# A change to a kernel

A Trainium2 kernel in raw Bass. Each change is traced through the code before it is run; then its result is given, and at the end why.

## The inputs

From the reference program:

~~~python
kernel_name = 'mk_gnn_ffn_d4_gnn_r32_24a8f5'
~~~

The reference program's inputs, by name, type and shape:

~~~text
x: float32 [3125, 256]
src: int32 [50000]
dst: int32 [50000]
edge_attr_64: float32 [50000, 64]
L0_gnn_W_fc: float32 [256, 256]
L0_gnn_W_e: float32 [64, 256]
L0_gnn_attn_h: float32 [8, 32]
L0_gnn_attn_e: float32 [8, 32]
L0_gnn_attn_t: float32 [8, 32]
L0_gnn_bias: float32 [8, 32]
L0_ffn_Wr: float32 [256, 8]
L0_ffn_br: float32 [8]
L0_ffn_W1: float32 [8, 256, 256]
L0_ffn_b1: float32 [8, 256]
L0_ffn_g1: float32 [8, 256]
L0_ffn_be1: float32 [8, 256]
L0_ffn_m1: float32 [8, 256]
L0_ffn_v1: float32 [8, 256]
L0_ffn_W2: float32 [8, 256, 256]
L0_ffn_b2: float32 [8, 256]
L0_ffn_g2: float32 [8, 256]
L0_ffn_be2: float32 [8, 256]
L0_ffn_m2: float32 [8, 256]
L0_ffn_v2: float32 [8, 256]
L0_ffn_Wo: float32 [8, 256, 256]
L0_ffn_bo: float32 [8, 256]
L1_gnn_Wq: float32 [256, 256]
L1_gnn_bq: float32 [256]
L1_gnn_Wk: float32 [256, 256]
L1_gnn_bk: float32 [256]
L1_gnn_Wv: float32 [256, 256]
L1_gnn_bv: float32 [256]
L1_gnn_Ws: float32 [256, 256]
L1_gnn_bs: float32 [256]
L1_gnn_Wl: float32 [3, 256, 256]
L1_gnn_bl: float32 [3, 256]
L1_gnn_Wr: float32 [3, 256, 256]
L1_gnn_gamma: float32 [3, 256]
L1_gnn_beta: float32 [3, 256]
L1_gnn_alpha_res: float32 []
L1_ffn_Wg: float32 [256, 8]
L1_ffn_bg: float32 [8]
L1_ffn_bias: float32 [8]
L1_ffn_W1: float32 [8, 256, 512]
L1_ffn_b1: float32 [8, 512]
L1_ffn_W2: float32 [8, 512, 256]
L1_ffn_b2: float32 [8, 256]
L2_gnn_W: float32 [256, 256]
L2_gnn_att_src: float32 [4, 64]
L2_gnn_att_dst: float32 [4, 64]
L2_gnn_bias: float32 [256]
L2_ffn_router_w: float32 [8, 256]
L2_ffn_w1: float32 [8, 256, 256]
L2_ffn_b1: float32 [8, 256]
L2_ffn_w2: float32 [8, 256, 256]
L2_ffn_b2: float32 [8, 256]
L3_gnn_W_in: float32 [256, 256]
L3_gnn_b_in: float32 [256]
L3_gnn_W_u0: float32 [320, 256]
L3_gnn_b_u0: float32 [256]
L3_gnn_W_u1: float32 [320, 256]
L3_gnn_b_u1: float32 [256]
L3_gnn_W_ro: float32 [256, 256]
L3_gnn_b_ro: float32 [256]
L3_ffn_W_fx: float32 [256, 512]
L3_ffn_b_fx: float32 [512]
L3_ffn_W_x: float32 [256, 512]
L3_ffn_b_x: float32 [512]
L3_ffn_W_slice: float32 [64, 64]
L3_ffn_b_slice: float32 [64]
L3_ffn_W_q: float32 [64, 64]
L3_ffn_W_k: float32 [64, 64]
L3_ffn_W_v: float32 [64, 64]
L3_ffn_W_out: float32 [512, 256]
L3_ffn_b_out: float32 [256]
L3_ffn_temperature: float32 [1, 8, 1, 1]
~~~

## The kernel

This version passes the check below. Parts that the changes do not touch are left out, as marked.

~~~python
from contextlib import ExitStack
import numpy as np
import concourse.bass as bass
from concourse import mybir
ALU = mybir.AluOpType
ACT = mybir.ActivationFunctionType
F32 = mybir.dt.float32
F32R = mybir.dt.float32r
BF16 = mybir.dt.bfloat16
I32 = mybir.dt.int32
U32 = mybir.dt.uint32
AX_X = mybir.AxisListType.X
ds = bass.ds
P = 128
# ... lines 15 to 18 left out
D = 256
KD = D // P
EA = 64
STEPS = 416
# ... lines 23 to 35 left out
W = 16
Q = 4
# ... lines 38 to 43 left out
LOOPS = STEPS // W
# ... lines 45 to 48 left out
assert STEPS % W == 0 and W == 4 * Q
class Order:
    def __init__(self, eng, sem, start=0):
        self.eng, self.sem, self.at = eng, sem, start
# ... lines 53 to 66 left out
    def sem(self, name):
        s = self.nc.alloc_semaphore(name + "_" + str(self.nc.next_id()))
        self.sems.append(s)
        return s
    def sb(self, name, shape, dt):
        return self.ctx.enter_context(self.nc.sbuf_tensor(name + "_" + str(self.nc.next_id()), shape, dt))
    def ps(self, name, shape, dt=F32):
# ... lines 74 to 83 left out
        sb, ps, sem = ph.sb, ph.ps, ph.sem
# ... lines 85 to 93 left out
        rows = sb("rows", [P, 2, NT], F32)
# ... lines 95 to 110 left out
        loaded, consts, counted, summed, done, own, stored, gown = (
            sem(x) for x in ("loaded", "consts", "counted", "summed", "done", "own", "stored", "gown"))
# ... lines 113 to 183 left out
def slot_tables(nc, g):
    with Phase(nc) as ph:
        sb, ps, sem = ph.sb, ph.ps, ph.sem
# ... lines 187 to 204 left out
        with nc.Block() as block:
            @block.gpsimd
            def _(pool):
                for q in range(GROUPS):
                    nc.gpsimd.indirect_dma_start(
                        out=ids_i[:, q, :, :].rearrange("p c l -> p (c l)"), out_offset=None, in_=g.ins["ids"],
# ... lines 211 to 285 left out
class Pairs:
    def __init__(self, nc, ph, g):
        sb, sem = ph.sb, ph.sem
        self.nc, self.g = nc, g
        self.src_i, self.dst_i, self.lo_i, self.tile_i = (sb(n, [ER, EC], I32) for n in ("src_i", "dst_i", "lo_i", "tile_i"))
        self.src, self.dst, self.lo, self.tile, self.row, self.first, self.part = (
            sb(n, [ER, EC], F32) for n in ("src", "dst", "lo", "tile", "row", "first", "part"))
        self.ends_i, self.ends = sb("ends_i", [P, 2, ROWS], I32), sb("ends", [P, 2, ROWS], F32)
        self.same = sb("same", [P, ROWS], BF16)
        self.loaded, self.own, self.cleared, self.xin, self.rows_in, self.ends_in, self.flagged, self.same_out = (
            sem(x) for x in ("loaded", "own", "cleared", "xin", "rows_in", "ends_in", "flagged", "same_out"))
    def load_x(self, sp):
        sp.dma_start(self.g.x[:], tile_rows(self.g.ins["x_in"])).then_inc(self.xin, 16)
    def load(self, sp):
# ... lines 300 to 302 left out
        sp.wait_ge(self.cleared, 1)
# ... lines 304 to 312 left out
    def clear(self, v):
        v.memset(self.g.head_i[:], -1).then_inc(self.cleared, 1)
# ... lines 315 to 317 left out
        src, dst, lo, tile, row, first, part = self.src, self.dst, self.lo, self.tile, self.row, self.first, self.part
# ... lines 319 to 343 left out
def put_counts(nc, g, pool, lo, hi):
    if lo == 0:
        pool.wait_ge(g.filled, 16 * (NT + 1) * CH)
    for j in range(lo, hi):
        if j and j % BK == 0:
            pool.wait_ge(g.put, 16 * j)
        nc.gpsimd.indirect_dma_start(
            out=g.counts, out_offset=bass.IndirectOffsetOnAxis(ap=g.put_at[:, j:j + 1], axis=0),
# ... lines 352 to 361 left out
def node_rows(nc, g, srcs, w_drams, cols, bias, sinks, ln=False, xn=None, xt=None, relu_add=None, heads=None, puts=(0, 0), early=(), feed=None,
              pairs=None, route=None):
    S = len(srcs)
# ... lines 365 to 369 left out
    with Phase(nc) as ph:
        sb, ps, sem = ph.sb, ph.ps, ph.sem
        w = sb("w", [P, S, KD, max(cols, 8)], F32)
        brow = sb("brow", [P, max(cols, 8)], F32)
        rows = sb("rows", [P, 2 * CH, D], F32) if ln and xn is None else None
# ... lines 375 to 383 left out
        w_in, own, rows_set, var_set, std_set, turned, taken, multiplied, summed, evacuated, stored = (sem(x) for x in (
            "w_in", "own", "rows_set", "var_set", "std_set", "turned", "taken", "multiplied", "summed", "evacuated", "stored"))
# ... lines 386 to 389 left out
        weighed = sb("weighed", [P, KD, D], F32) if per_head else None
        loads = 16 * (len(w_drams) + (1 if bias is not None else 0))
        stores = [(res, table) for _, _, res, table in sinks if table is not None]
# ... lines 393 to 400 left out
        with nc.Block() as block:
# ... lines 402 to 414 left out
            def _(sp):
# ... lines 416 to 427 left out
                for i in range(NT // CH if stores else 0):
                    sp.wait_ge(evacuated, i * CH + CH)
                    for res, table in stores:
                        sp.dma_start(tile_rows(table[i * TOK:(i + 1) * TOK, :]), res[:, i * CH:(i + 1) * CH, :]).then_inc(stored, 16)
# ... lines 432 to 438 left out
            def _(dve):
# ... lines 440 to 471 left out
                def fold(q):
                    for k in range(KD):
                        o.then(v.tensor_tensor(weighed[:, k, :], w[:, 0, k, 0:D], head_rows[q][:], ALU.mult))
                    o.wait()
                    for k in range(KD):
                        o.then(v.tensor_reduce(w[:, 0, k, w_cols + q * HN:w_cols + (q + 1) * HN],
                                               weighed[:, k, :].rearrange("p (h d) -> p h d", h=HN), AX_X, ALU.add))
# ... lines 479 to 565 left out
            def _(act):
                a = nc.scalar
                def take(n):
                    act.wait_ge(turned, n + 1)
                    if xt is not None:
                        a.activation(xt[:, :, n * P:(n + 1) * P], ps_t[:, n % 4, 0:K * P].rearrange("p (k n) -> p k n", k=K),
                                     ACT.Copy).then_inc(taken, 1)
                    else:
                        if n >= 4:
                            act.wait_ge(multiplied, n - 3)
                        a.activation(rows_t[:, n % 4, :, :].rearrange("p q n -> p (q n)"), ps_t[:, n % 4, 0:K * P],
                                     ACT.Copy).then_inc(taken, 1)
# ... lines 578 to 584 left out
                for n in range(NT):
# ... lines 586 to 589 left out
                    if by_act and cols:
                        act.wait_ge(multiplied, n + 1)
                        for c0, c1, res, _ in sinks:
                            ins = a.activation(res[:, n, :], ps_o[:, (n % DEPTH) * NB + c0 // 512, c0 % 512:c0 % 512 + c1 - c0], ACT.Copy)
# ... lines 594 to 601 left out
class Ring:
    def __init__(self, nc, ph, g, name, width):
        self.nc, self.g = nc, g
        self.rows = ph.sb(f"{name}_rows", [P, W, width], F32)
        self.got = [ph.sem(f"{name}_got{b}") for b in range(Q)]
    def program(self, pool, table, used, at, kept=None):
        for n in range(STEPS // Q):
# ... lines 609 to 612 left out
            for j in range(Q):
                self.nc.gpsimd.indirect_dma_start(
                    out=self.rows[:, (n % Q) * Q + j, :], out_offset=None, in_=table,
                    in_offset=bass.IndirectOffsetOnAxis(ap=self.g.src_a[:, n * Q + j:n * Q + j + 1], axis=0)
                ).then_inc(self.got[n % Q], 16)
def edge_sum(nc, g, table, acc, extra, heads=0):
    X = extra.shape[2] if extra is not None else 0
    C = D + X
    with Phase(nc) as ph:
        sb, ps, sem = ph.sb, ph.ps, ph.sem
        ring = Ring(nc, ph, g, "edge", D)
        odd = sb("odd", [P, NT, C], F32)
        sel = sb("sel", [P, 2, Q, P], F32)
# ... lines 626 to 628 left out
        zeroed, sel_set, extra_set, msg_set, summed, added, far_set = (sem(x) for x in (
            "zeroed", "sel_set", "extra_set", "msg_set", "summed", "added", "far_set"))
        share = 16 if table is None else 64
        with nc.Block() as block:
            @block.gpsimd
            def _(pool):
                if table is not None:
                    ring.program(pool, table, summed, lambda n: n * Q + Q + 8)
                for n in range(STEPS // Q if table is None else 0):
                    b = n % Q
                    pool.wait_ge(ring.got[b], (n // Q) * share + share)
# ... lines 640 to 646 left out
            def _(sp):
                for n in range(STEPS // Q if table is None else 0):
# ... lines 649 to 651 left out
                    sp.dma_start(ring.rows[:, b * Q:(b + 1) * Q, :].rearrange("p j d -> p (j d)"), g.slot_rows[n]
                                 ).then_inc(ring.got[b], 16)
            @block.vector
            def _(dve):
# ... lines 656 to 659 left out
                dve.sem_inc(added, 8)
                def prepare(i, b):
                    at = ds(i * W + b * Q, Q)
                    v.tensor_tensor(sel[:, b % 2, :, :], g.lane[:].unsqueeze(1).broadcast_to([P, Q, P]),
                                    g.loc_a[:, at].unsqueeze(2).broadcast_to([P, Q, P]), ALU.is_equal).then_inc(sel_set, 1)
                def add(i, b):
                    tiles = loaded(nc, mybir.EngineType.DVE, g.tile_row, i * W + b * Q, Q, NT - 1)
                    for j in range(Q):
                        n = b * Q + j
                        dve.wait_ge(summed, i * W + n + 9)
                        dve.wait_ge(added, i * W + n + 7)
                        to = (odd if j % 2 else acc)[:, ds(tiles[j], 1), 0:C].rearrange("p a c -> p (a c)")
                        v.tensor_tensor(to, to, ps_a[:, n % 8, 0:C], ALU.add).then_inc(added, 1)
# ... lines 673 to 685 left out
                dve.wait_ge(added, STEPS + 8)
                v.tensor_tensor(acc[:, :, 0:C], acc[:, :, 0:C], odd[:], ALU.add).then_inc(zeroed, 1)
            @block.scalar
            def _(act):
                def measure(n):
                    if n >= 2:
                        act.wait_ge(sel_set, n - 1)
# ... lines 693 to 696 left out
                if X:
                    measure(0)
                    for n in range(STEPS // Q):
# ... lines 700 to 702 left out
                        nc.scalar.activation(msg[:, n % 2, :, D:C], extra[:, n * Q:n * Q + Q, :], ACT.Copy).then_inc(extra_set, 1)
                        act.wait_ge(far_set, n + 1)
                        nc.scalar.activation(sel[:, n % 2, :, :], far[:, n % 2, :, :], ACT.Relu, scale=-1.0, bias=1.0).then_inc(sel_set, 1)
            @block.tensor
            def _(pe):
                pe.sem_inc(summed, 8)
                with nc.tensor.Fori(0, LOOPS) as i:
                    for b in range(Q):
                        pe.wait_ge(sel_set, i * Q + b + 1)
# ... lines 712 to 714 left out
                        else:
                            pe.wait_ge(ring.got[b], i * share + share)
                        for j in range(Q):
                            n = b * Q + j
                            rhs = msg[:, b % 2, j, :] if X else ring.rows[:, n, :]
                            pe.wait_ge(added, i * W + n + 1)
                            nc.tensor.matmul(ps_a[:, n % 8, 0:C], sel[:, b % 2, j, :], rhs, start=True, stop=True).then_inc(summed, 1)
def edge_logits(nc, g, table, width, node_cols, logits, value0, key0, second=None, attr_w=None, dot_scale=None, pairs=False):
    DEEP = 4
    C = node_cols.shape[2]
    H = logits.shape[2]
    with Phase(nc) as ph:
        sb, ps, sem = ph.sb, ph.ps, ph.sem
# ... lines 728 to 730 left out
        att = sb("att", [EA, W, P], F32) if attr_w is not None else None
        total = sb("total", [P, 2, Q, H], F32)
        prod = sb("prod", [P, Q, D], F32) if dot_scale else None
# ... lines 734 to 737 left out
        sel_set, made, read, own, merged, dumped = (sem(x) for x in ("sel_set", "made", "read", "own", "merged", "dumped"))
# ... lines 739 to 742 left out
        def product(b, j):
            if C > P:
                return ps_b[:, b % DEEP, j // 2, (j % 2) * 256:(j % 2) * 256 + C]
            return ps_b[:, b % DEEP, 0, j * P:j * P + C]
        with nc.Block() as block:
            @block.gpsimd
            def _(pool):
# ... lines 750 to 752 left out
                ring.program(pool, table, read, lambda n: n + DEEP + 1, kept)
            @block.sync
            def _(sp):
                with nc.sync.Fori(0, LOOPS) as i:
                    for b in range(Q):
                        sp.wait_ge(sel_set, i * Q + b + 1)
                        sp.dma_start(locs[:, b, :], g.loc_slots[ds(i * (W * P) + b * GP, GP)].partition_broadcast(P)
                                     ).then_inc(locs_in[b], 16)
                        if attr_w is not None:
                            rows = loaded(nc, mybir.EngineType.SP, g.row_row, i * W + b * Q, Q, ROWS - 1)
# ... lines 763 to 767 left out
            def _(act):
                for n in range(STEPS // Q):
                    b = n % Q
                    act.wait_ge(ring.got[b], (n // Q) * 64 + 64)
# ... lines 772 to 780 left out
            def _(dve):
                v = nc.vector
                dve.sem_inc(sel_set, 4)
                dve.sem_inc(read, DEEP)
                o = Order(dve, merged)
                def select(n):
                    b = n % Q
                    dve.wait_ge(locs_in[b], (n // Q) * 16 + 16)
                    v.tensor_scalar(sel_t[:, b % DEEP, :, :].rearrange("p j e -> p (j e)"), locs[:, b, :],
                                    g.pidx[:], None, ALU.is_equal).then_inc(sel_set, 1)
                def combine(n):
# ... lines 792 to 794 left out
                    dve.wait_ge(ring.got[b], (n // Q) * 64 + 64)
                    if dot_scale:
                        for j in range(Q):
                            ins = v.tensor_tensor_reduce(prod[:, j, :], ring.rows[:, b * Q + j, key0:key0 + D], product(b, j),
# ... lines 799 to 801 left out
                        v.tensor_copy(at, total[:, b % 2, :, :]).then_inc(read, 1)
                    else:
# ... lines 804 to 809 left out
                        v.scalar_tensor_tensor(at, total[:, b % 2, :, :], 0.2, total[:, b % 2, :, :], ALU.mult, ALU.max
                                               ).then_inc(read, 1)
# ... lines 812 to 853 left out
            def _(pe):
                pe.sem_inc(made, 4)
                with nc.tensor.Fori(0, LOOPS) as i:
                    for b in range(Q):
                        tiles = loaded(nc, mybir.EngineType.PE, g.tile_row, i * W + b * Q, Q, NT - 1)
                        pe.wait_ge(sel_set, i * Q + b + 5)
                        pe.wait_ge(read, i * Q + b + 1)
                        if attr_w is not None:
                            pe.wait_ge(att_in[b], i * 64 + 64)
                        for j in range(Q):
                            ins = nc.tensor.matmul(product(b, j), sel_t[:, b % DEEP, j, :],
                                                   node_cols[:, ds(tiles[j], 1), :].rearrange("p a c -> p (a c)"),
                                                   start=True, stop=attr_w is None)
                            if attr_w is not None:
                                ins = nc.tensor.matmul(product(b, j), att[:, b * Q + j, :], attr_w, start=False, stop=True)
                        ins.then_inc(made, 1)
def attend(nc, g, table, q, acc, scale):
    CS, LAG = W, 7
    V, NG, NCH = LAG + 2, STEPS // Q, STEPS // CS
# ... lines 873 to 884 stand in the diff
        far = sb("far", [P, 2, Q, P], F32)
        first = sb("first", [P, STEPS], F32)
        shrink = sb("shrink", [P, STEPS], F32)
        lower = sb("lower", [P, 2, CS], F32)
        cut = sb("cut", [CS, NCH, P], BF16)
        whole = sb("whole", [CS, NCH], F32)
        passing = sb("passing", [1, STEPS], F32)
        ends = sb("ends", [1, STEPS + 1], F32)
        tops = sb("tops", [CS, 2, P], F32)
        start = sb("start", [CS, 2], F32)
        drop = sb("drop", [CS, 2], F32)
        ones = sb("ones", [1, P], F32)
# ... lines 897 to 907 stand in the diff
            return ps_q[:, n % 2, j // 2, (j % 2) * D:(j % 2 + 1) * D]
        def turn_of(i):
            c, r = i // Q - 1, i % Q
            return (c, r) if 0 <= c < NCH else (c, -1)
        with nc.Block() as block:
# ... lines 913 to 925 stand in the diff
            def _(sp):
                sp.dma_start(cut[:], g.cut_slots[0:SLOTS].rearrange("(c r l) -> r c l", r=CS, l=P)).then_inc(cut_in, 16)
                for n in range(NG):
                    b = n % Q
                    if n >= Q:
                        sp.wait_ge(sel_set, n - Q + 1)
                    sp.dma_start(locs[:, b, :], g.loc_slots[n * GP:(n + 1) * GP].partition_broadcast(P)).then_inc(locs_in[b], 16)
# ... lines 933 to 944 stand in the diff
                    a.activation(ex[:, 0, at], lower[:, c % 2, :], ACT.Exp)
                    a.activation(ex[:, 1, at], ps_c[:, 192:192 + CS], ACT.Exp).then_inc(raised, 1)
                    act.wait_ge(raised, c + 1)
                    a.activation(less[:, at], ex[:, 0, at], ACT.Copy, scale=-1.0).then_inc(flipped, 1)
                def measure(m):
                    if m >= 2:
                        act.wait_ge(weighed, m - 1)
# ... lines 952 to 955 left out
                def weigh(m):
                    act.wait_ge(far_set, m + 1)
                    act.wait_ge(flipped, m // Q + 1)
                    if m >= 2:
                        act.wait_ge(summed, (m - 1) * Q)
                    for j in range(Q):
                        s = m * Q + j
                        ins = a.activation(sel[:, m % 2, j, :], far[:, m % 2, j, :], ACT.Relu,
# ... lines 964 to 971 stand in the diff
                    if 0 <= m < NG:
                        weigh(m)
                    c, r = turn_of(i)
                    if r == 2:
                        exponents(c)
            @block.vector
            def _(dve):
                v = nc.vector
                def select(n):
                    b = n % Q
                    dve.wait_ge(locs_in[b], (n // Q) * 16 + 16)
# ... lines 983 to 993 stand in the diff
                def add(k, tile):
                    dve.wait_ge(shrunk, 2 * (k // CS) + 2)
                    dve.wait_ge(added, k)
                    dve.wait_ge(summed, k + 1)
                    to = acc[:, ds(tile, 1), 0:C].rearrange("p a c -> p (a c)")
                    v.scalar_tensor_tensor(to, to, shrink[:, k:k + 1], ps_s[:, k % 3, 0:C], ALU.mult, ALU.add).then_inc(added, 1)
# ... lines 1000 to 1023 left out
                        dve.wait_ge(raised, c - 1)
                    v.tensor_tensor(lower[:, c % 2, :], lg[:, c * CS:(c + 1) * CS], ps_c[:, 176:176 + CS], ALU.subtract).then_inc(lowered, 1)
                def rescale(c):
                    at = slice(c * CS, (c + 1) * CS)
                    dve.wait_ge(raised, c + 1)
                    v.scalar_tensor_tensor(shrink[:, at], ex[:, 1, at], -1.0, first[:, at], ALU.add, ALU.mult).then_inc(shrunk, 1)
                    dve.wait_ge(shrunk, 2 * c + 1)
# ... lines 1031 to 1037 stand in the diff
                select(0)
                select(1)
                dve.wait_ge(spread, 1)
                v.tensor_copy(passing[:], ps_s[0:1, 0, 0:STEPS]).then_inc(kept, 1)
                v.tensor_scalar(first[:], ps_s[:, 1, 0:STEPS], g.pidx[:], None, ALU.is_equal).then_inc(placed, 1)
                dve.wait_ge(cleared, 4)
                dve.wait_ge(kept, 1)
                dve.wait_ge(placed, 1)
                tiles = [None, None]
                for i in range(NG + LAG + 1):
                    if i < NG:
                        dve.wait_ge(made, i + 1)
                        if i + 2 < NG:
                            select(i + 2)
                    m = i - LAG
                    if 0 <= m < NG:
                        tiles = [tiles[1], loaded(nc, mybir.EngineType.DVE, g.tile_row, m * Q, Q, NT - 1)]
                    elif m == NG:
                        tiles = [tiles[1], None]
                    c, r = turn_of(i)
                    for j in range(Q):
                        if i < NG:
# ... lines 1060 to 1074 left out
            def _(pe):
                t = nc.tensor
                def score(n, j, tile):
                    if j == 0:
                        pe.wait_ge(sel_set, n + 1)
                        if n >= 2:
                            pe.wait_ge(read, n - 1)
                    ins = t.matmul(product(n, j), sel_t[:, n % 2, j, :], q[:, ds(tile, 1), :].rearrange("p a c -> p (a c)"),
                                   start=True, stop=True)
                    if j == Q - 1:
                        ins.then_inc(made, 1)
                def total(m, j):
# ... lines 1087 to 1096 stand in the diff
                        pe.wait_ge(raised, c)
                    t.transpose(ps_c[0:CS, 0:P], lg[:, c * CS:(c + 1) * CS], g.ident[:]).then_inc(turned, 1)
                def turn_peaks(c):
                    pe.wait_ge(chained, 3 * c + 1)
                    t.transpose(ps_c[0:1, P:P + CS], tops[:, c % 2, P - 1:P], g.ident[0:CS, 0:CS]).then_inc(turned, 1)
                def turn_carries(c):
                    pe.wait_ge(chained, 3 * c + 2)
# ... lines 1104 to 1112 left out
                for c in range(NCH):
                    t.transpose(ps_s[0:1, 0, c * CS:(c + 1) * CS], whole[:, c:c + 1], g.ident[0:CS, 0:CS])
                pe.wait_ge(cleared, 4)
                t.matmul(ps_s[:, 1, 0:STEPS], ones[:], g.loc_a[0:1, :], start=True, stop=True).then_inc(spread, 1)
# ... lines 1117 to 1119 left out
                for i in range(NG + LAG):
                    m = i - LAG
                    if i + 1 < NG:
# ... lines 1123 to 1127 left out
                    for j in range(Q):
                        if i + 1 < NG:
                            score(i + 1, j, tiles[j])
                        if 0 <= m < NG:
# ... lines 1132 to 1140 left out
class Late:
    def __init__(self, nc, ph, g):
        self.nc, self.g = nc, g
        self.rows = ph.sb("late_rows", [P, W, D], F32)
        self.got = [ph.sem(f"late_got{b}") for b in range(Q)]
        self.kept = [ph.sem(f"late_kept{b}") for b in range(Q)]
    def gather(self, pool, n):
# ... lines 1148 to 1150 left out
        for j in range(Q):
            self.nc.gpsimd.indirect_dma_start(
                out=self.rows[:, b * Q + j, :], out_offset=None, in_=self.g.tab,
                in_offset=bass.IndirectOffsetOnAxis(ap=self.g.src_a[:, n * Q + j:n * Q + j + 1], axis=0)
            ).then_inc(self.got[b], 16)
    def store(self, sp, n):
        b = n % Q
        sp.wait_ge(self.got[b], 64 * (n // Q) + 64)
        sp.dma_start(self.g.slot_rows[n], self.rows[:, b * Q:(b + 1) * Q, :].rearrange("p j d -> p (j d)")).then_inc(self.kept[b], 16)
def table_logits(nc, g, late, gathers, a_s, node_cols, logits, second):
    H = logits.shape[2]
    SG = STEPS // Q
    with Phase(nc) as ph:
        sb, ps, sem = ph.sb, ph.ps, ph.sem
        rows = sb("rows", [1, Q, 2, GP], BF16)
        ones = sb("ones", [1, P], BF16)
        sel_t, far, from_t = (sb(n, [P, 2, Q, P], BF16) for n in ("sel_t", "far", "from_t"))
        table = sb("table", [P, 3, NT, H], BF16)
# ... lines 1169 to 1175 left out
        ps_a, ps_b, ps_l, ps_s = (ps(n, [P, 2, 512]) for n in ("ps_a", "ps_b", "ps_l", "ps_s"))
        rows_in = [sem(f"rows_in{b}") for b in range(Q)]
        ready, laned, thirds, sel_set, far_set, from_set, made, chosen, parted, copied, summed, read, spread = (sem(x) for x in (
            "ready", "laned", "thirds", "sel_set", "far_set", "from_set", "made", "chosen", "parted", "copied", "summed", "read", "spread"))
        with nc.Block() as block:
# ... lines 1181 to 1201 left out
            def _(act):
                def measure(n):
# ... lines 1204 to 1206 left out
                    nc.scalar.activation(far[:, n % 2, :, :].rearrange("p j e -> p (j e)"), ps_s[:, n % 2, :], ACT.Abs, bias=minus[:]
# ... lines 1208 to 1218 left out
            def _(pe):
                def broadcast(n):
                    b = n % Q
                    pe.wait_ge(rows_in[b], 32 * (n // Q) + 32)
                    if n >= 2:
                        pe.wait_ge(sel_set, n - 1)
                        pe.wait_ge(far_set, n - 1)
                    nc.tensor.matmul(ps_l[:, n % 2, :], ones[:], rows[:, b, 0, :], start=True, stop=True)
                    nc.tensor.matmul(ps_s[:, n % 2, :], ones[:], rows[:, b, 1, :], start=True, stop=True).then_inc(spread, 1)
# ... lines 1228 to 1231 left out
                for n in range(SG):
                    tiles = loaded(nc, mybir.EngineType.PE, g.tile_row, n * Q, Q, NT - 1)
                    pe.wait_ge(sel_set, n + 1)
# ... lines 1235 to 1238 left out
                    for j in range(Q):
                        for c in range(3):
                            nc.tensor.matmul(ps_a[:, n % 2, j * NT * H:(j + 1) * NT * H], from_t[:, n % 2, j, :],
                                             table[:, c, :, :].rearrange("p t h -> p (t h)"), start=c == 0, stop=c == 2)
# ... lines 1243 to 1250 left out
            def _(dve):
                v = nc.vector
                def select(n):
# ... lines 1254 to 1256 left out
                    v.tensor_scalar(sel_t[:, n % 2, :, :].rearrange("p j e -> p (j e)"), ps_l[:, n % 2, :],
                                    g.pidx[:], None, ALU.is_equal).then_inc(sel_set, 1)
# ... lines 1259 to 1273 left out
                def add(n):
# ... lines 1275 to 1277 left out
                    if n >= 2:
                        dve.wait_ge(read, n - 1)
                    v.tensor_tensor(total[:, n % 2, :, :], part[:, n % 2, :, :], both[:, :, 0:H], ALU.add).then_inc(summed, 1)
                def leak(n):
                    dve.wait_ge(summed, n + 1)
                    v.scalar_tensor_tensor(logits[:, n * Q:n * Q + Q, :], total[:, n % 2, :, :], 0.2, total[:, n % 2, :, :], ALU.mult, ALU.max
                                           ).then_inc(read, 1)
# ... lines 1285 to 1289 left out
                v.tensor_copy(table[:, 0, :, :], a_s).then_inc(thirds, 1)
                v.tensor_copy(columns[:, :, 0, :], node_cols[:]).then_inc(thirds, 1)
                dve.wait_ge(thirds, 2)
                v.tensor_tensor(left[:, 0, :, :], a_s, table[:, 0, :, :], ALU.subtract).then_inc(thirds, 1)
                v.tensor_tensor(rest[:, 0, :, :], node_cols[:], columns[:, :, 0, :], ALU.subtract).then_inc(thirds, 1)
                dve.wait_ge(thirds, 4)
                v.tensor_copy(table[:, 1, :, :], left[:, 0, :, :]).then_inc(thirds, 1)
                v.tensor_copy(columns[:, :, 1, :], rest[:, 0, :, :]).then_inc(thirds, 1)
                dve.wait_ge(thirds, 6)
                v.tensor_tensor(left[:, 1, :, :], left[:, 0, :, :], table[:, 1, :, :], ALU.subtract).then_inc(thirds, 1)
                v.tensor_tensor(rest[:, 1, :, :], rest[:, 0, :, :], columns[:, :, 1, :], ALU.subtract).then_inc(thirds, 1)
                dve.wait_ge(thirds, 8)
                v.tensor_copy(table[:, 2, :, :], left[:, 1, :, :]).then_inc(thirds, 1)
# ... lines 1303 to 1315 left out
def late_sum(nc, g, late, have, acc, extra, heads):
    X = extra.shape[2]
    C = D + X
# ... lines 1319 to 1325 left out
    with Phase(nc) as ph:
        sb, ps, sem = ph.sb, ph.ps, ph.sem
        rows = sb("sum_rows", [P, W, D], F32)
        odd = sb("odd", [P, NT, C], F32)
        sel, far = (sb(n, [P, 2, Q, P], F32) for n in ("sel", "far"))
# ... lines 1331 to 1333 left out
        zeroed, sel_set, extra_set, msg_v, msg_p, summed, added, far_set = (sem(x) for x in (
            "zeroed", "sel_set", "extra_set", "msg_v", "msg_p", "summed", "added", "far_set"))
        def product(eng, n):
            b = n % Q
            return eng.tensor_tensor(
                msg[:, n % 2, :, 0:D].rearrange("p j (h d) -> p j h d", h=heads),
                rows[:, b * Q:(b + 1) * Q, :].rearrange("p j (h d) -> p j h d", h=heads),
                extra[:, n * Q:n * Q + Q, 0:heads].unsqueeze(3).broadcast_to([P, Q, heads, D // heads]), ALU.mult)
        with nc.Block() as block:
            @block.gpsimd
            def _(pool):
                done = have
                for n in range(SG):
# ... lines 1347 to 1350 left out
                    if by_pool[n]:
# ... lines 1352 to 1357 left out
                        product(nc.gpsimd, n).then_inc(msg_p, 1)
# ... lines 1359 to 1373 left out
            def _(act):
                def measure(n):
                    if n >= 2:
                        act.wait_ge(sel_set, n - 1)
# ... lines 1378 to 1382 left out
                for n in range(SG):
# ... lines 1384 to 1387 left out
                    nc.scalar.activation(msg[:, n % 2, :, D:C], extra[:, n * Q:n * Q + Q, :], ACT.Copy).then_inc(extra_set, 1)
                    act.wait_ge(far_set, n + 1)
                    nc.scalar.activation(sel[:, n % 2, :, :], far[:, n % 2, :, :], ACT.Relu, scale=-1.0, bias=1.0).then_inc(sel_set, 1)
            @block.tensor
            def _(pe):
                for n in range(SG):
                    pe.wait_ge(sel_set, n + 1)
# ... lines 1395 to 1399 left out
                    for j in range(Q):
                        s = n * Q + j
                        if s >= 8:
                            pe.wait_ge(added, s - 7)
                        nc.tensor.matmul(ps_a[:, s % 8, 0:C], sel[:, n % 2, j, :], msg[:, n % 2, j, :], start=True, stop=True).then_inc(summed, 1)
            @block.vector
            def _(dve):
                v = nc.vector
                def multiply(n):
                    if not by_pool[n]:
# ... lines 1410 to 1412 left out
                        product(v, n).then_inc(msg_v, 1)
                def add(n):
                    tiles = loaded(nc, mybir.EngineType.DVE, g.tile_row, n * Q, Q, NT - 1)
                    for j in range(Q):
                        s = n * Q + j
                        dve.wait_ge(summed, s + 1)
                        if s >= 2:
                            dve.wait_ge(added, s - 1)
                        to = (odd if j % 2 else acc)[:, ds(tiles[j], 1), 0:C].rearrange("p a c -> p (a c)")
                        v.tensor_tensor(to, to, ps_a[:, s % 8, 0:C], ALU.add).then_inc(added, 1)
# ... lines 1423 to 1430 left out
                dve.wait_ge(added, STEPS)
                v.tensor_tensor(acc[:, :, 0:C], acc[:, :, 0:C], odd[:], ALU.add).then_inc(zeroed, 1)
def segment_max(nc, g, logits, maxima, H, puts=(0, 0), late=None, gathers=(0, 0)):
    C = {8: 16, 4: 32, 1: 104}[H]
    CH_, L = C * H, STEPS // C
    S = L * P
    B4 = -(-L // 4)
    with Phase(nc) as ph:
        sb, ps, sem = ph.sb, ph.ps, ph.sem
# ... lines 1440 to 1444 left out
        through = sb("through", [CH_, 2], F32)
# ... lines 1446 to 1451 left out
        ps_s = ps("ps_s", [P, 512])
        cut_in, own, laid, turned, kept, ended, lined, carried, begun, topped, back, taken = (sem(x) for x in (
            "cut_in", "own", "laid", "turned", "kept", "ended", "lined", "carried", "begun", "topped", "back", "taken"))
        with nc.Block() as block:
# ... lines 1456 to 1474 left out
            def _(pe):
# ... lines 1476 to 1489 left out
                for n in range(2):
                    ins = t.transpose(ps_s[0:CH_, n:n + 1], given[:, n, :, :].rearrange("a c h -> a (c h)"), g.ident[0:1, 0:1])
# ... lines 1492 to 1502 left out
            def _(act):
                for k in range(B4):
                    n = min(4, L - k * 4)
                    act.wait_ge(turned, k + 1)
                    nc.scalar.activation(lt[:, k * 512:k * 512 + n * P], ps_x[0:CH_, k % 4, 0:n * P], ACT.Copy).then_inc(kept, 1)
                to = maxima.rearrange("p (c q) h -> p q c h", c=C)
                for k in range(B4):
# ... lines 1510 to 1512 left out
                    for q in range(n):
                        ins = nc.scalar.activation(to[:, k * 4 + q, :, :], of[:, q, :].rearrange("p (c h) -> p c h", h=H), ACT.Copy)
                    ins.then_inc(taken, 1)
            @block.vector
            def _(dve):
# ... lines 1518 to 1539 left out
                o.link(v.tensor_copy(start[:], ps_s[0:CH_, 0:2]))
                o.link(v.tensor_tensor_scan(fwd[:], cut[:, 0:S], lt[:], start[:, 0:1], ALU.add, ALU.max))
                v.tensor_tensor_scan(bwd[:, ::-1], cut[:, S:0:-1], fwd[:, ::-1], start[:, 1:2], ALU.add, ALU.max).then_inc(topped, 1)
def mean_layers(nc, g, h, hr, rdeg, w, rows):
# ... lines 1544 to 1546 left out
    with Phase(nc) as ph:
        sb, ps, sem = ph.sb, ph.ps, ph.sem
# ... lines 1549 to 1551 left out
        sel = sb("sel", [P, 2, P], F32R)
# ... lines 1553 to 1559 left out
        based, used, summed, sel_set, whole, halved, combined, rectified, turned, taken, made, split, spread, final = (sem(x) for x in (
            "based", "used", "summed", "sel_set", "whole", "halved", "combined", "rectified", "turned", "taken", "made", "split", "spread", "final"))
        both = lambda a: a.rearrange("p s d -> p (s d)")
        with nc.Block() as block:
# ... lines 1564 to 1578 left out
            def _(pe):
# ... lines 1580 to 1594 left out
                for l in range(L):
# ... lines 1596 to 1601 left out
                    for i in range(T):
# ... lines 1603 to 1619 left out
                        else:
                            pe.wait_ge(sel_set, l * NT + i)
                            pe.wait_ge(combined, l * T + 1)
                            nc.tensor.matmul(ps_a[:, q % 2, :], sel[:, i % 2, :], both(shared[:]), start=False, stop=True
                                             ).then_inc(summed, 1)
            @block.scalar
            def _(act):
                def take(p):
# ... lines 1628 to 1630 left out
                    nc.scalar.activation(new_t[:, p % 2, :, :].rearrange("p k n -> p (k n)"), ps_t[:, p % 2, 0:D], ACT.Copy).then_inc(taken, 1)
# ... lines 1632 to 1638 left out
            def _(dve):
# ... lines 1640 to 1647 left out
                def choose(l, t):
                    if l or t >= 2:
                        dve.wait_ge(summed, l * T + t if t >= 2 else l * T)
                    v.tensor_scalar(sel[:, (t + 1) % 2, :], g.lane[:], behind[:, t:t + 1], None, ALU.is_equal).then_inc(sel_set, 1)
# ... lines 1652 to 1715 left out
def experts(nc, g, xt, hidden, w_last, b_last, wts, ws, w_in):
# ... lines 1717 to 1730 left out
    with Phase(nc) as ph:
        sb, ps, sem = ph.sb, ph.ps, ph.sem
# ... lines 1733 to 1738 left out
        b_in, made, shaped, made_y, added, stored, wc_in, based = (sem(x) for x in (
            "b_in", "made", "shaped", "made_y", "added", "stored", "wc_in", "based"))
        with nc.Block() as block:
# ... lines 1742 to 1750 left out
            def _(pe):
                with nc.tensor.Fori(0, NT // CH) as i:
# ... lines 1753 to 1768 left out
                    def outer_layer(e):
                        pe.wait_ge(shaped, i * NI + done[(e, L - 1)])
                        for t in range(CH):
                            n = out_at[(e, t)]
                            pe.wait_ge(added, i * NO + max(n - 3, 0))
# ... lines 1774 to 1795 left out
            def _(dve):
                v = nc.vector
                dve.wait_ge(b_in, 16)
                with nc.vector.Fori(0, NT // CH) as i:
                    dve.wait_ge(added, i * NO)
# ... lines 1801 to 1811 left out
                    for n, (e, t) in enumerate(outer):
                        dve.wait_ge(made_y, i * NO + n + 1)
                        if e:
                            dve.wait_ge(added, i * NO + out_at[(e - 1, t)] + 1)
# ... lines 1816 to 1818 left out
                        ins.then_inc(added, 1)
                    dve.wait_ge(added, i * NO + NO)
# ... lines 1821 to 1835 left out
        sb = ph.sb
# ... lines 1837 to 1871 left out
        sb = ph.sb
# ... lines 1873 to 1895 left out
class Router:
    def __init__(self, nc, ph, g, slots, w, bias_rows):
        sb, sem = ph.sb, ph.sem
        self.nc, self.g, self.slots, self.w, self.bias_rows = nc, g, slots, w, bias_rows
        self.before, self.ones = sb("before", [P, P], F32), sb("ones", [P, P], F32)
# ... lines 1901 to 1913 left out
        self.eid, self.row = sb("eid", [1, ES + 3], I32), sb("row", [1, ES + 3], I32)
        self.rows = [sb(f"row{n}", [P, NE], F32) for n in range(len(bias_rows))]
# ... lines 1916 to 1967 left out
    def scatter(self, pool, xn):
        for i in range(NT // CH):
            pool.wait_ge(self.ranked, i + 1)
            for t in range(i * CH, i * CH + CH):
                for c in range(2):
                    self.nc.gpsimd.indirect_dma_start(
                        out=self.g.moe_x, out_offset=bass.IndirectOffsetOnAxis(ap=self.into[:, c, t:t + 1], axis=0),
# ... lines 1975 to 2009 left out
def routed_experts(nc, g, xn, w_first, func, b1, wl, b_out, w_in, LOADS, route, skip=False):
    F = w_first.shape[2]
    M = F // P
# ... lines 2013 to 2015 left out
    with Phase(nc) as ph:
        sb, ps, sem = ph.sb, ph.ps, ph.sem
# ... lines 2018 to 2028 left out
        turned, taken, made, shaped, made_y, added, skipped = (sem(x) for x in (
            "turned", "taken", "made", "shaped", "made_y", "added", "skipped"))
        def at(i, j):
            return (i, j) if j < R else (i + 1, j - R)
        with nc.Block() as block:
# ... lines 2034 to 2055 left out
            def _(pe):
# ... lines 2057 to 2076 left out
                def last(i, j, e):
                    pe.wait_ge(shaped, i * R + j + 1 + R)
                    pe.wait_ge(added, i * R + j + 1 + (2, 0, 1)[j])
# ... lines 2080 to 2099 left out
            def _(act):
# ... lines 2101 to 2103 left out
                def take(i, j):
# ... lines 2105 to 2107 left out
                    a.activation(xs_t[:, j, :, :].rearrange("p k n -> p (k n)"), ps_t[:, j, 0:D], ACT.Copy).then_inc(taken, 1)
# ... lines 2109 to 2116 left out
                def keep(i, j):
                    act.wait_ge(added, i * R + j + 1 + R)
# ... lines 2119 to 2142 left out
            def _(dve):
                v = nc.vector
                dve.sem_inc(added, R)
# ... lines 2146 to 2149 left out
                with nc.vector.Fori(0, ES // R) as i:
                    es = loaded(nc, mybir.EngineType.DVE, eid, i * R, R, NE - 1)
                    for j in range(R):
                        dve.wait_ge(made_y, i * R + j + 1 + R)
                        dve.wait_ge(out[j], i * 16)
                        v.tensor_tensor(y[:, j, :], ps_y[:, j % 2, 0:D], b_out[:, ds(es[j], 1), :].rearrange("p a c -> p (a c)"),
                                        ALU.add).then_inc(added, 1)
# ... lines 2157 to 2161 left out
class Chosen:
# ... lines 2163 to 2170 left out
    def fetch(self, pool):
        for t in range(NT):
            if t >= CH:
                pool.wait_ge(self.mixed, 2 * (t - CH) + 2)
            for c in range(2):
                self.nc.gpsimd.indirect_dma_start(
                    out=self.back[:, t % CH, c, :], out_offset=None, in_=self.g.moe_y,
# ... lines 2178 to 2188 left out
class Highest:
# ... lines 2190 to 2196 left out
    def fetch(self, pool):
        for n in range(NT):
            self.nc.gpsimd.indirect_dma_start(
                out=self.top[:, n, :], out_offset=None, in_=self.g.seg_rows,
# ... lines 2201 to 2247 left out
        x, feat, rows = self.g.x[:, at, :], self.acc[:, at, 0:D], self.hw[:, at, :]
# ... lines 2249 to 2258 left out
        sb = ph.sb
# ... lines 2260 to 2306 left out
        sb = ph.sb
# ... lines 2308 to 2317 left out
        sb = ph.sb
# ... lines 2319 to 2356 left out
        sb = ph.sb
# ... lines 2358 to 2365 left out
def edge_max(nc, g, table, w_dram):
    R = 3
    HG = GP // 2
    with Phase(nc) as ph:
        sb, ps, sem = ph.sb, ph.ps, ph.sem
        rows = sb("max_rows", [P, W, D], F32)
# ... lines 2372 to 2375 left out
        back = sb("back", [P, W, D], F32)
        ps_t = ps("ps_t", [P, R, 2, 512])
        ps_b = ps("ps_b", [P, 2, 512])
        got = [sem(f"got{b}") for b in range(Q)]
# ... lines 2380 to 2382 left out
        w_in, zeroed, made, turned, ran, returned, taken = (sem(x) for x in (
            "w_in", "zeroed", "made", "turned", "ran", "returned", "taken"))
        with nc.Block() as block:
            @block.gpsimd
            def _(pool):
                for n in range(RG):
# ... lines 2389 to 2391 left out
                    for j in range(Q):
                        nc.gpsimd.indirect_dma_start(
                            out=rows[:, b * Q + j, :], out_offset=None, in_=table,
                            in_offset=bass.IndirectOffsetOnAxis(ap=g.src_r[:, n * Q + j:n * Q + j + 1], axis=0)
                        ).then_inc(got[b], 16)
# ... lines 2397 to 2410 left out
            def _(pe):
# ... lines 2412 to 2423 left out
                def turn(n):
                    b = n % Q
                    pe.wait_ge(got[b], 64 * (n // Q) + 64)
# ... lines 2427 to 2454 left out
            def _(act):
                for n in range(RG):
# ... lines 2457 to 2459 left out
                    for k in range(2):
                        act.wait_ge(returned, 2 * n + k + 1)
                        s = b * Q + 2 * k
                        nc.scalar.activation(back[:, s:s + 2, :].rearrange("p j d -> p (j d)"), ps_b[:, k, :], ACT.Copy).then_inc(taken, 1)
# ... lines 2464 to 2493 left out
        sb = ph.sb
# ... lines 2495 to 2503 left out
def ffn3(nc, g):
    H, G, C = 8, 64, 64
    M = H // 2
    with Phase(nc) as ph:
        sb = ph.sb
# ... lines 2509 to 2518 left out
def slice_weights(nc, g, ph, wt, tok, H, G, C, M):
    sb = ph.sb
# ... lines 2521 to 2526 left out
    with Phase(nc) as p2:
        sb, ps, sem = p2.sb, p2.ps, p2.sem
# ... lines 2529 to 2535 left out
        clear, w_in, wx_in, small_in, turned, taken, spread, made, own, placed = (sem(x) for x in (
            "clear", "w_in", "wx_in", "small_in", "turned", "taken", "spread", "made", "own", "placed"))
        with nc.Block() as block:
# ... lines 2539 to 2571 left out
            def _(act):
                for k in range(KD):
                    act.wait_ge(turned, k + 1)
                    nc.scalar.activation(wx_t[:, k, :, :].rearrange("p m n -> p (m n)"), ps_w[:, k, :], ACT.Copy).then_inc(taken, 1)
# ... lines 2576 to 2594 left out
    with Phase(nc) as p2:
        sb, ps, sem = p2.sb, p2.ps, p2.sem
# ... lines 2597 to 2600 left out
        ps_l, ps_s = ps("ps_l", [P, 2, 512]), ps("ps_s", [P, M, 512])
        ps_f, ps_t = ps("ps_f", [P, 512]), ps("ps_t", [P, 512])
        ones, lmade, added, peaked, zset, eset, fmade, fset, wset, tmade, ttaken, smade, summed, turned_over, ended = (
            sem(x) for x in ("ones", "lmade", "added", "peaked", "zset", "eset", "fmade", "fset", "wset", "tmade", "ttaken",
                             "smade", "summed", "turned_over", "ended"))
        flat = lambda a: a.rearrange("p h n -> p (h n)")
        with nc.Block() as block:
            @block.tensor
            def _(pe):
                def first(t):
                    if t >= 2:
                        pe.wait_ge(added, t - 1)
# ... lines 2613 to 2639 left out
            def _(act):
                a = nc.scalar
                def values(t):
# ... lines 2643 to 2645 left out
                    a.activation(fx[:, t % 3, :, 0:P], ps_f[:].rearrange("p (m c) -> p m c", m=M), ACT.Copy).then_inc(fset, 1)
                def keep(t):
                    act.wait_ge(tmade, t + 1)
                    a.activation(wt[:, :, t * P:(t + 1) * P], ps_t[:].rearrange("p (m n) -> p m n", m=M), ACT.Copy).then_inc(ttaken, 1)
# ... lines 2650 to 2660 left out
            def _(dve):
                v = nc.vector
                def add(t):
# ... lines 2664 to 2666 left out
                    v.tensor_tensor(flat(z[:, t % 3, :, :]), ps_l[:, t % 2, :], bz[:], ALU.add).then_inc(added, 1)
                def peak(t):
                    dve.wait_ge(added, t + 1)
# ... lines 2670 to 2708 left out
                for m in range(M):
                    v.tensor_copy(tok[:, m, :], ps_s[:, m, 0:P + 1]).then_inc(ended, 1)
# ... lines 2711 to 2715 left out
    sb, ps, sem = ph.sb, ph.ps, ph.sem
# ... lines 2717 to 2815 left out
def slices_out(nc, g, ph, wt, mix, M):
    ps, sem = ph.ps, ph.sem
    ps_o = ps("ps_o", [P, 8, 512])
    made, added, stored = (sem(x) for x in ("made", "added", "stored"))
    with nc.Block() as block:
        @block.sync
        def _(sp):
            for i in range(NT // CH):
                sp.wait_ge(added, i * CH + CH)
# ... lines 2825 to 2827 left out
        def _(pe):
            for t in range(NT):
                if t >= 8:
                    pe.wait_ge(added, t - 7)
# ... lines 2832 to 2835 left out
        def _(dve):
            for t in range(NT):
                dve.wait_ge(made, t + 1)
                nc.vector.tensor_tensor(g.x[:, t, :], g.x[:, t, :], ps_o[:, t % 8, 0:D], ALU.add).then_inc(added, 1)
def build(nc, ins, out):
    g = Net()
    g.ins, g.out = ins, out
    def dram(name, shape, dt=F32):
        return nc.dram_tensor(name, shape, dt, kind="Internal").ap()
    with ExitStack() as ctx:
        def sb(name, shape, dt=F32):
            return ctx.enter_context(nc.sbuf_tensor(name, shape, dt))
# ... lines 2848 to 2942 left out
    ins = {k[3:]: nc.dram_tensor(k, a.shape, mybir.dt.from_np(a.dtype), kind="ExternalInput").ap()
           for k, a in arrays.items()}
# ... lines 2945 to 2948 left out
~~~

## The check

Each version is built for the chip and then run in the instruction-level simulator with its race detector on. The run must end, and the outputs must be finite and agree with the reference within bounds. A version can fail by a data race, a semaphore race, a deadlock, NaN or inf, wrong values, a read of memory that it has not written, or a refusal by the build. The simulator fills memory that was never written with NaN and refuses most reads of bytes that still belong to an earlier tile.

## Change 1, to the kernel above

~~~diff
--- before.py
+++ after.py
@@ -873,12 +873,10 @@
     C = D + 1
     with Phase(nc) as ph:
         sb, ps, sem = ph.sb, ph.ps, ph.sem
-        rows = sb("pair_rows", [P, W, 2 * D], F32)
-        vals = sb("vals", [P, V, Q, C], F32)
+        rows = sb("pair_rows", [P, V, Q, 2 * D + 4], F32)
         locs = sb("locs", [P, Q, GP], BF16)
         sel_t = sb("sel_t", [P, 2, Q, P], F32)
         sel = sb("sel", [P, 2, Q, P], F32)
-        prod = sb("prod", [P, Q, D], F32)
         lg = sb("lg", [P, STEPS], F32)
         ex = sb("ex", [P, 2, STEPS], F32)
         less = sb("less", [P, STEPS], F32)
@@ -897,11 +895,11 @@
         ps_q = ps("ps_q", [P, 2, 2, 512])
         ps_s = ps("ps_s", [P, 3, 512])
         ps_c = ps("ps_c", [P, 512])
-        got = [sem(f"got{b}") for b in range(Q)]
+        got = [sem(f"got{b}") for b in range(V)]
         locs_in = [sem(f"locs_in{b}") for b in range(Q)]
         cut_in, cleared, through, spread, kept, placed = (sem(x) for x in ("cut_in", "cleared", "through", "spread", "kept", "placed"))
-        sel_set, made, read, copied, weighed, summed, added = (sem(x) for x in (
-            "sel_set", "made", "read", "copied", "weighed", "summed", "added"))
+        sel_set, made, read, weighed, summed, added = (sem(x) for x in (
+            "sel_set", "made", "read", "weighed", "summed", "added"))
         turned, chained, own, lowered, raised, shrunk, flipped, far_set = (sem(x) for x in (
             "turned", "chained", "own", "lowered", "raised", "shrunk", "flipped", "far_set"))
         def product(n, j):
@@ -913,13 +911,13 @@
             @block.gpsimd
             def _(pool):
                 for n in range(NG):
-                    b = n % Q
-                    if n >= Q:
-                        pool.wait_ge(read, n - Q + 1)
-                        pool.wait_ge(copied, n - Q + 1)
+                    b = n % V
+                    if n >= V:
+                        pool.wait_ge(summed, (n - V) * Q + Q)
+                        pool.wait_ge(read, n - V + 1)
                     for j in range(Q):
                         nc.gpsimd.indirect_dma_start(
-                            out=rows[:, b * Q + j, :], out_offset=None, in_=table,
+                            out=rows[:, b, j, 0:2 * D], out_offset=None, in_=table,
                             in_offset=bass.IndirectOffsetOnAxis(ap=g.src_a[:, n * Q + j:n * Q + j + 1], axis=0)
                         ).then_inc(got[b], 16)
             @block.sync
@@ -933,12 +931,6 @@
             @block.scalar
             def _(act):
                 a = nc.scalar
-                def copy(n):
-                    b = n % Q
-                    act.wait_ge(got[b], 64 * (n // Q) + 64)
-                    if n >= V:
-                        act.wait_ge(summed, (n - V) * Q + Q)
-                    a.activation(vals[:, n % V, :, 0:D], rows[:, b * Q:(b + 1) * Q, D:2 * D], ACT.Copy).then_inc(copied, 1)
                 def exponents(c):
                     at = slice(c * CS, (c + 1) * CS)
                     act.wait_ge(lowered, c + 1)
@@ -964,8 +956,6 @@
                                            scale=less[:, s:s + 1], bias=ex[:, 0, s:s + 1])
                     ins.then_inc(weighed, 1)
                 for i in range(NG + LAG):
-                    if i < NG:
-                        copy(i)
                     m = i - LAG
                     if -1 <= m < NG - 1:
                         measure(m + 1)
@@ -983,11 +973,11 @@
                     v.tensor_scalar(sel_t[:, n % 2, :, :].rearrange("p j e -> p (j e)"), locs[:, b, :],
                                     g.pidx[:], None, ALU.is_equal).then_inc(sel_set, 1)
                 def score(n, j):
-                    b, s = n % Q, n * Q + j
+                    b, s = n % V, n * Q + j
                     if j == 0:
-                        dve.wait_ge(got[b], 64 * (n // Q) + 64)
+                        dve.wait_ge(got[b], 64 * (n // V) + 64)
                         dve.wait_ge(read, n)
-                    ins = v.tensor_tensor_reduce(prod[:, j, :], rows[:, b * Q + j, 0:D], product(n, j),
+                    ins = v.tensor_tensor_reduce(rows[:, n % V, j, 0:D], rows[:, b, j, 0:D], product(n, j),
                                                  scale, 0.0, ALU.mult, ALU.add, lg[:, s:s + 1])
                     if j == Q - 1:
                         ins.then_inc(read, 1)
@@ -1031,7 +1021,7 @@
                     v.tensor_scalar(shrink[:, at], shrink[:, at], 1.0, None, ALU.add).then_inc(shrunk, 1)
                 v.memset(ones[:], 1.0).then_inc(cleared, 1)
                 v.memset(ends[:, 0:1], -BIG).then_inc(cleared, 1)
-                v.memset(vals[:, :, :, D:C], 1.0).then_inc(cleared, 1)
+                v.memset(rows[:, :, :, 2 * D:2 * D + 1], 1.0).then_inc(cleared, 1)
                 v.memset(acc[:, :, 0:C], 0.0).then_inc(cleared, 1)
                 dve.wait_ge(cut_in, 16)
                 v.tensor_reduce(whole[:], cut[:], AX_X, ALU.min).then_inc(through, 1)
@@ -1087,10 +1077,10 @@
                     k = m * Q + j
                     if j == 0:
                         pe.wait_ge(weighed, m + 1)
-                        pe.wait_ge(copied, m + 1)
+                        pe.wait_ge(got[m % V], 64 * (m // V) + 64)
                     if k >= 3:
                         pe.wait_ge(added, k - 2)
-                    t.matmul(ps_s[:, k % 3, 0:C], sel[:, m % 2, j, :], vals[:, m % V, j, :], start=True, stop=True).then_inc(summed, 1)
+                    t.matmul(ps_s[:, k % 3, 0:C], sel[:, m % 2, j, :], rows[:, m % V, j, D:D + C], start=True, stop=True).then_inc(summed, 1)
                 def turn_logits(c):
                     pe.wait_ge(read, (c + 1) * Q)
                     if c:
~~~

### Trace

1. The diff, hunk by hunk.
- Hunk 1: `rows` becomes `[P, V, Q, 2 * D + 4]`. `vals` and `prod` go.
- Hunk 2: `got` has V semaphores instead of Q, and `copied` is dropped.
- Hunk 3 (Pool): slot `n % V`, waits on `summed` and `read`, destination `rows[:, b, j, 0:2 * D]`.
- Hunk 4 (ACT): the `copy` definition goes.
- Hunk 5 (ACT): the call of `copy(i)` goes.
- Hunk 6 (DVE): `score` indexes by V and writes its product over `rows[..., 0:D]`.
- Hunk 7 (DVE): the memset of ones moves to column `2 * D` of `rows`.
- Hunk 8 (PE): `total` waits on `got[m % V]` and reads `rows[..., D:D + C]`.

2. Numbers. Q = 4, W = CS = 16, LAG = 7, V = 9, NG = 104, D = 256, C = 257. Old bytes per partition: 16·512·4 = 32768, 9·4·257·4 = 37008 and 4·256·4 = 4096, in all 73872. New: 9·4·516·4 = 74304. Growth is 432 bytes. The other tensors are partly unseen, so no total is formed. Semaphores rise by five and fall by one. The printed names in this phase come to about 33, against the 256 that the Trainium skill's overview gives.

3. Column layout. The gather fills columns 0..511 with the table's 2·D columns, the same width the old row had. The memset fills column 512, and columns 513..515 are untouched. The matmul reads `D:D + C` = 256..512, which is 256 values and the one. No read touches the pad, so NaN fill there is harmless. A 257-column fp32 moving operand from SBUF with a unit step stays below 512 columns and starts on a 4-byte multiple.

4. Could the memset race with the gather? Pool issues gather 0 with no wait on `cleared`. Its bytes are 0..2047 of a 2064-byte row and the memset's are 2048..2051, so none is shared. Later gathers never touch column 512, so the one survives all reuse of the slot. The reader is PE, which has `pe.wait_ge(cleared, 4)` before its main loop. The four increments are `ones`, `ends`, `rows` and `acc`, so 4 still means all of them.

5. Counts on `got`. Slot b takes groups b, b+9, b+18 and so on, each adding 4·16 = 64. For n = 0 the wait is 64 on `got[0]`; n = 9 gives 128 on `got[0]`; n = 50 is slot 5, 50 // 9 = 5, wait 384, after six gathers (5, 14, 23, 32, 41, 50) = 384; n = 103 is slot 4, wait 768, after twelve gathers. PE uses the same formula with m. Could a later gather's increments satisfy an earlier wait? Gather n+9 issues only after `summed` reaches 4n+4 and `read` reaches n+1. Both come after the PE and DVE waits of group n have passed, so only one group's four DMAs can be filling the semaphore, and only the full count is waited for.

6. Reuse of the slot. For n = 9 Pool waits `summed >= 4` (group 0's four matmuls) and `read >= 1`. For n = 103 it waits `summed >= 380`, which is groups 0..94, and `read >= 95`. The `read` increment rides on j = 3 alone. Does it cover the new in-place writes of j = 0..2? The DVE queue is strict FIFO by the skill's PSUM page, though FIFO issue alone is not completion. In the passing code PE's `turn_logits` reads `lg` columns written by j = 0..2 behind the same `read` count, a cross-engine dependence of the same form. The skill's Vector page adds that the next op does not start until the pipe empties, which also supports it.

7. In-place product. Output and first input are the identical access pattern, with the same start and step; the second input is PSUM, the only PSUM tensor input. The Vector page's overlap warning concerns partially overlapping, shifted operands and 2-port modes. Two source tensors with one in PSUM leave no 2-port mode. Each logit reads its row only once, so overwriting 0..255 destroys nothing needed: PE's range begins at 256. DVE writing 0..255 beside PE reading 256..512 shares no byte.

8. Removed `copy`. Its waits were `got` and `summed`. Did later ACT work lean on them? `weigh` waits `far_set`, `flipped` and `summed`; `exponents` waits `lowered`; the printed part of `measure` waits `weighed`. Its body is left out, but the gathered rows had no printed user on ACT except the copy. PE's former `copied` wait is replaced by `got` directly, so DMA to PE is ordered.

9. Deadlock is the sharpest suspicion, because gather n now needs group n−9 summed, whereas before it needed `copied` of n−4 and hence `summed` of n−13. Take n = 9. `total(0, ·)` runs in PE iteration 7, interleaved with `score(8, j)`, which waits `sel_set` 9 (selected in DVE iteration 6) and `read` 7 (DVE iteration 6). Neither needs gather 9. `total(0)` needs `weighed` 1, hence `flipped` 1, from `exponents(0)` at ACT iteration 6. That needs the chunk 0 chain, whose logits are groups 0..3, with turns at iterations 4..6. All those groups are in the first nine slots.

10. The other arm is `added`. `total(0, 3)` has k = 3 and waits `added >= 1`. The exact lag of DVE's adds is in left-out lines, but two tile lists and one extra iteration bound it to about one group, so `add(0)` falls in iteration 7 or 8. DVE meets gather 9 only at iteration 9.

11. General n. Group n−9 belongs to chunk c with 4c+3 <= n−6, so the logits needed are at most group n−6. Its `exponents` lies at iteration 4c+6 <= n−3. PE totals it at iteration n−2. DVE stops for gather n at iteration n. Each of these arrows points to an earlier iteration, with one or more to spare. At n = 103: total 94 at PE iteration 101, chunk 23, logits through group 95, exponents at 98. No cycle appears, and the slots suffice.

12. Weighing. No fault survives the printed lines. The riskiest new access is Pool's refill of a slot that DVE overwrites and PE reads; `pool.wait_ge(summed, (n - V) * Q + Q)` and `pool.wait_ge(read, n - V + 1)` close it. What remains is the unseen placement of adds and an unseen space total growing by 432 bytes. The forecast is a pass.

Verdict before the run: it passes the check (chance of passing: 86 in 100).

### Result

The version passed the check.

## Why change 1 passed

A near version failed with a data race:

~~~text
RaceCondition: Single-core race (core 0)
WRITE(prod_11948) without proper synchronization with prior op WRITE(prod_11948) which is DVE instruction #2560, but this WRITE is only synchronized with DVE instructions through #2558.
Prior Instruction I-15047 : DVE TENSOR_TENSOR_REDUCE wait:S[read_11988]>=0 out=[dt.float32@prod_11948_set:[[256, 128], [1, 256]], dt.float32@lg_11949_set:[[416, 128], [1, 1]]] in=[dt.float32@pair_rows_11944_set:[[18576, 128], [1, 256]], dt.float32@ps_q_11964_set:[[2048, 128], [1, 256]], 0, 0.0625] isa_opcode=174 verify=True op_name=TENSOR_TENSOR_REDUCE rd1_en=True subdim=0 shape=CustomDveShape.TTSS imm2=0.0 row=1 perf_max=0 stateful=False 
[cut]
~~~

From that version to this one:

~~~diff
--- before.py
+++ after.py
@@ -878,5 +878,4 @@
         sel_t = sb("sel_t", [P, 2, Q, P], F32)
         sel = sb("sel", [P, 2, Q, P], F32)
-        prod = sb("prod", [P, D], F32)
         lg = sb("lg", [P, STEPS], F32)
         ex = sb("ex", [P, 2, STEPS], F32)
@@ -979,5 +978,5 @@
                         dve.wait_ge(got[b], 64 * (n // V) + 64)
                         dve.wait_ge(read, n)
-                    ins = v.tensor_tensor_reduce(prod[:], rows[:, b, j, 0:D], product(n, j),
+                    ins = v.tensor_tensor_reduce(rows[:, n % V, j, 0:D], rows[:, b, j, 0:D], product(n, j),
                                                  scale, 0.0, ALU.mult, ALU.add, lg[:, s:s + 1])
                     if j == Q - 1:
~~~

The discarded product of `tensor_tensor_reduce` needs somewhere to go. The easiest break was that scratch output: within a group, `score` waits only at `j == 0` (`dve.wait_ge(read, n)`), and only `j == Q - 1` increments `read`, so nothing in `score` orders the four instructions of one group against each other.

The near version sent all four to one tile, `prod[:]`. Its message reports a write of `prod` after DVE instruction #2560, synchronized only through #2558: two DVE writes of the same bytes with no wait between them. The two are likely neighbouring `j` of one group.

Here the output is `rows[:, n % V, j, 0:D]`, a separate place per `j`, so the four writes share no byte. It is also the instruction's own first input, dead once scored; PE reads `rows[:, m % V, j, D:D + C]`, columns 256 to 512. The slot's next write is the gather nine groups later, behind `pool.wait_ge(read, n - V + 1)` and `pool.wait_ge(summed, (n - V) * Q + Q)`. The old `prod[:, j, :]` was kept apart by `j` too, and across groups by the wait on `read`.

The rule, from the message: on DVE, same-engine order alone does not count as synchronization for overlapping writes.

On a chip. No chip run of this version is shown, and a pass in the simulator leaves that open.

The trace in hindsight. The forecast was right. Step 7 (distinct halves, in-place operand) with step 6 (refill waits) decided it, but neither asked whether two products of one group share bytes; `j` in the output index is what the near version lacked. Step 6 leaned on the Vector page's "the next op does not start until the pipe empties"; that support is false, because the page says that this gap is not a data-visibility fence and that an op that is not held starts earlier. The step's conclusion, that the count on `j == Q - 1` covers the group, is borne out by the pass. Step 11 is true, its bound "with 4c+3 <= n−6" included. For n = 103, group 94 is in chunk 23, whose last group is 95, below 103−6 = 97; for n = 9, chunk 0 ends at 3 = n−6; for n = 13, group 4 is in chunk 1, ending at 7 = n−6, so the bound holds. Steps 10 and 12 rested on left-out lines; the pass settles deadlock and space.

To carry over. When scratch outputs are merged or moved into a live buffer, list the writes on the same engine that have no wait or explicit drain between them covering the earlier one, and check that each has its own bytes, and that the buffer's refill waits on a count that covers them.
